# A change to a kernel

A Trainium2 kernel in raw Bass. Each change is traced through the code before it is run; then its result is given, and at the end why.

## The inputs

From the reference program:

~~~python
kernel_name = 'mk_decoder_postln_d2_seqx_r4_038e91'
~~~

The reference program's inputs, by name, type and shape:

~~~text
x: float32 [32, 256, 256]
ctx_1024: float32 [32, 77, 256]
mask_BxS2_ik0: int32 [32, 77]
L0_attn_Wq: float32 [256, 256]
L0_attn_bq: float32 [256]
L0_attn_Wk: float32 [256, 256]
L0_attn_bk: float32 [256]
L0_attn_Wv: float32 [256, 256]
L0_attn_bv: float32 [256]
L0_attn_Wo: float32 [256, 256]
L0_attn_bo: float32 [256]
L0_xattn_w_q: float32 [256, 256]
L0_xattn_w_kv: float32 [256, 512]
L0_xattn_w_proj: float32 [256, 256]
L0_xattn_b_proj: float32 [256]
L0_xattn_g_x: float32 [256]
L0_xattn_b_x: float32 [256]
L0_xattn_g_kv: float32 [256]
L0_xattn_b_kv: float32 [256]
L0_ffn_attn_mask: bool [1024, 1024]
L0_ffn_Wg: float32 [256, 16]
L0_ffn_Wq: float32 [16, 256, 64]
L0_ffn_bq: float32 [16, 64]
L0_ffn_Wkv: float32 [16, 256, 128]
L0_ffn_bkv: float32 [16, 128]
L0_ffn_Wo: float32 [16, 64, 256]
L0_ffn_bo: float32 [256]
L0_ffn_ln_g: float32 [256]
L0_ffn_ln_b: float32 [256]
L1_attn_g: float32 [256]
L1_attn_W_in: float32 [1024, 256]
L1_attn_W_out: float32 [256, 512]
L1_attn_conv_w: float32 [512, 4]
L1_attn_conv_b: float32 [512]
L1_attn_W_x: float32 [33, 512]
L1_attn_W_dt: float32 [512, 1]
L1_attn_b_dt: float32 [512]
L1_attn_A_log: float32 [512, 16]
L1_attn_D: float32 [512]
L1_xattn_Wq: float32 [256, 256]
L1_xattn_bq: float32 [256]
L1_xattn_Wk: float32 [256, 256]
L1_xattn_bk: float32 [256]
L1_xattn_Wv: float32 [256, 256]
L1_xattn_bv: float32 [256]
L1_xattn_Wo: float32 [256, 256]
L1_xattn_bo: float32 [256]
L1_ffn_w_gate: float32 [1024, 256]
L1_ffn_w_up: float32 [1024, 256]
L1_ffn_w_down: float32 [256, 1024]
~~~

## The kernel

This version passes the check below. Parts that the changes do not touch are left out, as marked.

~~~python
import concourse.bass as bass
from concourse import mybir
from contextlib import ExitStack
fp32 = mybir.dt.float32
bf16 = mybir.dt.bfloat16
i32 = mybir.dt.int32
ALU = mybir.AluOpType
ACT = mybir.ActivationFunctionType
AX = mybir.AxisListType
P = 128
B = 32
S = 256
D = 256
T = S // P
C = D // P
# ... lines 16 to 29 left out
    def sb(self, name, shape, dt=fp32):
        return self.ctx.enter_context(self.nc.sbuf_tensor(f"{self.name}_{name}", shape, dt))
    def ps(self, name, shape, dt=fp32):
        return self.ctx.enter_context(self.nc.psum_tensor(f"{self.name}_{name}", shape, dt))
    def sem(self, name):
        return self.nc.alloc_semaphore(name=f"{self.name}_{name}")
    def block(self):
        return self.ctx.enter_context(self.nc.Block())
class Chain:
    def __init__(self, eng, sem, per_turn):
        self.eng, self.sem, self.per_turn, self.done, self.turn = eng, sem, per_turn, 0, None
    def begin(self, turn):
        assert self.turn is None
        self.base, self.turn, self.n = self.done, turn, 0
    def end(self, turns):
        assert self.n == self.per_turn, (self.n, self.per_turn)
        self.done, self.turn = self.base + turns * self.per_turn, None
    def mark(self, ins):
        ins.then_inc(self.sem, 1)
        if self.turn is None:
            self.done += 1
        else:
            self.n += 1
    def wait(self):
        if self.turn is None:
            self.eng.wait_ge(self.sem, self.done)
        else:
            self.eng.wait_ge(self.sem, self.turn * self.per_turn + (self.base + self.n))
    def __call__(self, ins):
        self.mark(ins)
        self.wait()
def in_turns(eng, step, turns, per, around, link=None):
# ... lines 62 to 87 left out
        link(v.scalar_tensor_tensor(out=rest[:, :] if k == 1 else out[:, :], in0=parts[:, k, :],
                                    scalar=pick[:, k:k + 1], in1=rest[:, :], op0=ALU.mult, op1=ALU.add))
# ... lines 90 to 92 left out
        self.ident = st.sb("ident", [P, P])
# ... lines 94 to 105 left out
def linear_attention(nc, x_in, x_out, wqT, bq, wkvT, bkv, woT, bo, ident_d, blocks_d):
    PER = 4
# ... lines 108 to 112 left out
    with Stage(nc, "la") as st:
        sb, ps, sem = st.sb, st.ps, st.sem
        ident = sb("ident", [P, P])
# ... lines 116 to 148 left out
        w_loaded = sem("w_loaded")
        x_loaded = [sem(f"x_loaded{b}") for b in range(PER)]
        y_stored = [sem(f"y_stored{p}") for p in range(2)]
        xT_made, xT_copied = sem("xT_made"), sem("xT_copied")
# ... lines 153 to 157 left out
        proj_made, res_added = sem("proj_made"), sem("res_added")
        var_ready, rstd_ready, y_ready = sem("var_ready"), sem("rstd_ready"), sem("y_ready")
        dve_chain, pool_chain = sem("dve_chain"), sem("pool_chain")
        block = st.block()
        loads = ((ident[:, :], ident_d), (blocks[:, :], blocks_d),
                 (wq[:, :, :], wqT.rearrange("(c p) f -> p c f", p=P)),
                 (wkv[:, :, :], wkvT.rearrange("(c p) f -> p c f", p=P)),
                 (wo[:, :, :], woT.rearrange("(c p) f -> p c f", p=P)),
                 (bq_c[:, :], bq),
                 (bkv_r[:, :], bkv.partition_broadcast(P)),
# ... lines 168 to 304 left out
        def _(dve):
# ... lines 306 to 309 left out
            def residual(j, b):
                p = b % 2
                dve.wait_ge(proj_made, number(j, b) + 1)
                dve.wait_ge(biased, number(j, b) + 1)
                dve.tensor_tensor(r[:, p], pY[:, :, :], x[:, b], ALU.add).then_inc(res_added, 1)
                dve.wait_ge(res_added, number(j, b) + 1)
                for t in range(T):
                    last = dve.bn_stats(stats[:, p, t, :], r[:, p, t, :])
                link(last)
                dve.memset(spacer[:, :], 0.0)
                for t in range(T):
                    last = dve.bn_aggr(mv[:, p, t, :], stats[:, p, t, :])
                last.then_inc(var_ready, 1)
# ... lines 323 to 360 left out
def cross_attention(nc, name, x_in, x_out, ctx_d, wq_d, wkv_d, wo_d, bo_d, ident_d, heads_d,
# ... lines 362 to 370 left out
    with Stage(nc, name) as st:
        sb, ps, sem = st.sb, st.ps, st.sem
        ident = sb("ident", [P, P])
# ... lines 374 to 434 left out
        w_loaded, setup_done = sem("w_loaded"), sem("setup_done")
        x_loaded = [sem(f"x_loaded{b}") for b in range(4)]
        c_loaded = [sem(f"c_loaded{b}") for b in range(4)]
        y_stored = [sem(f"y_stored{p}") for p in range(2)]
        n_var, n_rstd_ready, n_ready = sem("n_var"), sem("n_rstd_ready"), sem("n_ready")
        xT_made, xT_copied, cT_made, cT_copied = sem("xT_made"), sem("xT_copied"), sem("cT_made"), sem("cT_copied")
# ... lines 441 to 448 left out
        oT_made, oT_ready, proj_made, res_added = sem("oT_made"), sem("oT_ready"), sem("proj_made"), sem("res_added")
        var_ready, rstd_ready, y_ready = sem("var_ready"), sem("rstd_ready"), sem("y_ready")
# ... lines 451 to 455 left out
        loads = [(ident[:, :], ident_d), (head_of[:, :], heads_d),
# ... lines 457 to 464 left out
        def batches(eng, batch, link=None):
# ... lines 466 to 472 left out
        def _(sp):
            for dst, src in loads:
                sp.dma_start(dst, src).then_inc(w_loaded, 16)
            def load_x(b, at):
                sp.dma_start(x[:, b], batch_tiles(x_in, at)).then_inc(x_loaded[b], 16)
# ... lines 478 to 651 left out
        def _(act):
# ... lines 653 to 723 left out
            def norm_apply(j, b):
# ... lines 725 to 728 left out
                act.activation(cn[:, p, :], cx[:, b, :], ACT.Identity, bias=n_shift[0:CTX, p, T:T + 1],
                               scale=n_rstd[0:CTX, p, T:T + 1]).then_inc(n_ready, 1)
# ... lines 731 to 826 left out
        def _(dve):
# ... lines 828 to 871 left out
            def residual(j, b):
                p = b % 2
                dve.wait_ge(proj_made, number(j, b) + 1)
                dve.wait_ge(bias_added, number(j, b) + 1)
                if not (type(j) is int and j == 0 and b < 2):
                    dve.wait_ge(y_ready, number(j, b) - 1)
                link(dve.tensor_tensor(r[:, p], pG[0][:, :].rearrange("p (t d) -> p t d", t=T), x[:, b], ALU.add))
                dve.sem_inc(res_added, 1)
            def moments(j, b):
                p = b % 2
                for t in range(T):
                    last = dve.bn_stats(stats[:, p, t, :], r[:, p, t, :])
                link(last)
                dve.memset(spacer[:, :], 0.0)
                for t in range(T):
                    last = dve.bn_aggr(mv[:, p, t, :], stats[:, p, t, :])
                last.then_inc(var_ready, 1)
# ... lines 889 to 912 left out
def cross_attention_in_halves(nc, name, x_in, x_out, ctx_d, wq_d, wkv_d, wo_d, bo_d, ident_d, heads_d,
# ... lines 914 to 923 left out
    with Stage(nc, name) as st:
        sb, ps, sem = st.sb, st.ps, st.sem
        ident = sb("ident", [P, P])
# ... lines 927 to 989 left out
        w_loaded, setup_done = sem("w_loaded"), sem("setup_done")
        x_loaded = [sem(f"x_loaded{b}") for b in range(4)]
        c_loaded = [sem(f"c_loaded{b}") for b in range(4)]
        y_stored = [sem(f"y_stored{p}") for p in range(2)]
        n_var, n_rstd_ready, n_ready = sem("n_var"), sem("n_rstd_ready"), sem("n_ready")
        xT_made, xT_copied, cT_made, cT_copied = sem("xT_made"), sem("xT_copied"), sem("cT_made"), sem("cT_copied")
# ... lines 996 to 1004 left out
        oT_made, oT_ready, proj_made, res_added = sem("oT_made"), sem("oT_ready"), sem("proj_made"), sem("res_added")
        var_ready, rstd_ready, y_ready = sem("var_ready"), sem("rstd_ready"), sem("y_ready")
# ... lines 1007 to 1011 left out
        loads = [(ident[:, :], ident_d), (head_of[:, :], heads_d),
# ... lines 1013 to 1020 left out
        def batches(eng, batch, link=None):
# ... lines 1022 to 1028 left out
        def _(sp):
            for dst, src in loads:
                sp.dma_start(dst, src).then_inc(w_loaded, 16)
            def load_x(b, at):
                sp.dma_start(x[:, b], batch_tiles(x_in, at)).then_inc(x_loaded[b], 16)
# ... lines 1034 to 1216 left out
        def _(act):
# ... lines 1218 to 1289 left out
            def norm_apply(j, b):
# ... lines 1291 to 1294 left out
                act.activation(cn[:, p, :], cx[:, b, :], ACT.Identity, bias=n_shift[0:CTX, p, T:T + 1],
                               scale=n_rstd[0:CTX, p, T:T + 1]).then_inc(n_ready, 1)
# ... lines 1297 to 1395 left out
        def _(dve):
# ... lines 1397 to 1446 left out
            def residual(j, b):
                p = b % 2
                dve.wait_ge(proj_made, number(j, b) + 1)
                dve.wait_ge(bias_added, number(j, b) + 1)
                if not (type(j) is int and j == 0 and b < 2):
                    dve.wait_ge(y_ready, number(j, b) - 1)
                link(dve.tensor_tensor(r[:, p], pG[0][:, :].rearrange("p (t d) -> p t d", t=T), x[:, b], ALU.add))
                dve.sem_inc(res_added, 1)
            def moments(j, b):
                p = b % 2
                for t in range(T):
                    last = dve.bn_stats(stats[:, p, t, :], r[:, p, t, :])
                link(last)
                dve.memset(spacer[:, :], 0.0)
                for t in range(T):
                    last = dve.bn_aggr(mv[:, p, t, :], stats[:, p, t, :])
                last.then_inc(var_ready, 1)
# ... lines 1464 to 1493 left out
def expert_attention(nc, x_in, x_out, wg_d, wq_d, wkv_d, wo_d, bqkv_d, bo_d, ln_d, ident_d, iota_d, posmask_d,
# ... lines 1495 to 1499 left out
    WS = 4
    PER = 7
# ... lines 1502 to 1506 left out
    with Stage(nc, "ea") as outer:
        ident = outer.sb("ident", [P, P])
# ... lines 1509 to 1521 left out
        w_loaded = [outer.sem(f"w_loaded{q}") for q in range(WS)]
# ... lines 1523 to 1539 left out
        with Stage(nc, "route") as st:
# ... lines 1541 to 1563 left out
            x_loaded = [sem(f"x_loaded{g}") for g in range(NG)]
# ... lines 1565 to 1567 left out
            sel_ready, slots_made, slots_copied, chain = sem("sel_ready"), sem("slots_made"), sem("slots_copied"), sem("chain")
            block = st.block()
            loads = [(ident[:, :], ident_d), (wg[:, :, :], wg_d.rearrange("(c p) e -> p c e", p=P)),
# ... lines 1571 to 1695 left out
        with Stage(nc, "expert") as st:
# ... lines 1697 to 1713 left out
            out_made, out_copied, chain = sem("out_made"), sem("out_copied"), sem("chain")
# ... lines 1715 to 1846 left out
        with Stage(nc, "scatter") as st:
# ... lines 1848 to 1864 left out
            py = [ps(f"py{k}", [P, 2, D]) for k in range(2)]
            y_stored = sem("y_stored")
            slots_ready, turn_made, turn_copied, y_made = sem("slots_ready"), sem("turn_made"), sem("turn_copied"), sem("y_made")
            res_added, biased, var_ready = sem("res_added"), sem("biased"), sem("var_ready")
            rstd_ready, shift_ready = sem("rstd_ready"), sem("shift_ready")
            z_ready, scaled, r2_added, y_ready = sem("z_ready"), sem("scaled"), sem("r2_added"), sem("y_ready")
            chain, pool_chain = sem("chain"), sem("pool_chain")
# ... lines 1872 to 1909 left out
            def _(act):
# ... lines 1911 to 1919 left out
                def normalise(out, src, n, which, ready):
                    for t in range(2):
                        at = 2 * which + t
                        last = act.activation(out[:, t, :], src[:, t, :], ACT.Identity, bias=shift[:, n % 2, at:at + 1],
                                              scale=rstd[:, n % 2, at:at + 1])
# ... lines 1925 to 1964 left out
            def _(dve):
                def moments(src, n, which):
                    for t in range(2):
                        last = dve.bn_stats(stats[:, which, t, :], src[:, t, :])
                    link(last)
                    dve.memset(spacer[:, :], 0.0)
                    for t in range(2):
                        last = dve.bn_aggr(mv[:, n % 2, 2 * which + t, :], stats[:, which, t, :])
                    return last
                def first(k):
                    dve.wait_ge(y_made, k + 1)
                    at_least(dve, z_ready, k - R + 1)
                    dve.tensor_tensor(r[:, k % R], py[k % 2][:, :, :], pair_tiles(k), ALU.add).then_inc(res_added, 1)
                def second(k):
                    dve.wait_ge(scaled, k + 1)
# ... lines 1980 to 1984 left out
                for k in range(BUNDLES + 1):
# ... lines 1986 to 1989 left out
                    if k < NU:
                        dve.wait_ge(res_added, k + 1)
# ... lines 1992 to 2000 left out
                    if k < BUNDLES:
                        last.then_inc(var_ready, 1)
def mamba(nc, x_in, x_out, ct_dram, g_d, win_d, wout_d, conv_d, wx_d, dtp_d, alog_d, ident_d):
    DI = wout_d.shape[0]
    IC = DI // P
    N = alog_d.shape[2]
    GB = 2
    NG = B // GB
    TT = GB * T
    GS = GB * S
# ... lines 2011 to 2014 left out
    with Stage(nc, "ma") as st:
        sb, ps, sem = st.sb, st.ps, st.sem
        ident = sb("ident", [P, P])
        twice = sb("twice", [P, P])
        skip = sb("skip", [P, IC, P])
        gain = sb("gain", [P, C])
        win = sb("win", [P, C, 2 * DI])
        wout = sb("wout", [P, IC, D])
        wx = sb("wx", [P, IC, 2 * N + 1])
        wx_cols = sb("wx_cols", [P, IC, 2 * N + 1])
        ones = sb("ones", [1, P])
        conv = sb("conv", [P, IC, 5])
        dtp = sb("dtp", [P, 3, IC])
        A = sb("A", [P, IC, N])
# ... lines 2029 to 2039 left out
        xnT = sb("xnT", [P, C, GS])
        xc = sb("xc", [P, 2, IC, GS])
        sz = sb("sz", [P, 2, TT, DI])
        dt = sb("dt", [P, 2, IC, GS])
        b_t = sb("b_t", [P, 2, TT, N])
        ct = sb("ct", [P, GS])
# ... lines 2046 to 2048 left out
        uT = sb("uT", [P, 2, TT, DI])
        bu = sb("bu", [P, 2, TT, DI])
# ... lines 2051 to 2054 left out
        gT = sb("gT", [P, TT, DI])
# ... lines 2056 to 2060 left out
        rstd = sb("rstd", [P, TT])
        y = sb("y", [P, TT, D])
# ... lines 2063 to 2069 stand in the diff
        tap_ready = sem("tap_ready")
        xT_made, xT_copied, in_made, conv_done = sem("xT_made"), sem("xT_copied"), sem("in_made"), sem("conv_done")
        z_made, z_copied, silu_done, sz_ready = sem("z_made"), sem("z_copied"), sem("silu_done"), sem("sz_ready")
# ... lines 2073 to 2078 left out
        a_ready, scanned, multiplied = sem("a_ready"), sem("scanned"), sem("multiplied")
        summed, gated, yv_made, yv_copied, out_made = sem("summed"), sem("gated"), sem("yv_made"), sem("yv_copied"), sem("out_made")
# ... lines 2081 to 2090 stand in the diff
            return sum(n for k, n in table.items() if k <= s)
        def groups(eng, group, link=None, turns=NG // 2 - 1):
# ... lines 2093 to 2107 left out
        def _(sp):
            def load_x(g):
                sp.dma_start(x[:, :, :], xf_in[g]).then_inc(x_loaded, 16)
            def load_xr(g):
                sp.dma_start(xr[:, :, :], xf_in[g]).then_inc(xr_loaded, 16)
# ... lines 2113 to 2116 left out
            def store_c(g, par):
                sp.wait_ge(ct_copied, g + 1)
                sp.dma_start(ct_dram[par], ct[0:2 * N + 1, :]).then_inc(ct_stored, 16)
            def store_y(g, half):
                sp.wait_ge(y_ready, 2 * g + (half + 1))
                sp.dma_start(xf_out[g][:, 2 * half:2 * half + 2, :], y[:, 2 * half:2 * half + 2, :]).then_inc(y_stored, 16)
            def group(g, par, first, last):
                for s in range(N):
                    if s == 1 and not last and not (type(g) is int and g + 2 >= NG):
                        sp.wait_ge(xT_made, 2 * g + 4)
                        load_x(g + 2)
# ... lines 2128 to 2136 left out
                    sp.wait_ge(multiplied, K * g + (IC * s + 12))
                    if s + 4 < N:
# ... lines 2139 to 2149 stand in the diff
            for s in range(4):
                load_c(0, 0, s)
# ... lines 2152 to 2154 left out
            sp.wait_ge(y_stored, 16 * (2 * NG + 2))
        @block.tensor
        def _(pe):
            def turn_x(n, c):
                if c == 0:
                    pe.wait_ge(rdiag_ready, n + 1)
                if not (type(n) is int and n == 0):
                    pe.wait_ge(z_copied if c else uT_copied, 4 * n)
                for t in range(TT):
                    last = pe.matmul(pm[c][:, t * P:(t + 1) * P], x[:, t, c * P:(c + 1) * P], rdiag[:, t, :],
                                     start=True, stop=True)
                last.then_inc(xT_made, 1)
            def project_x(n, f, c):
                if c == 0:
                    if f > 0:
                        pe.wait_ge(conv_done, IC * n + f)
                    else:
                        pe.wait_ge(xT_copied, 2 * n + 2)
                last = pe.matmul(pm[0][:, :], win[:, c, f * P:(f + 1) * P], xnT[:, c, :], start=(c == 0), stop=(c == C - 1))
                if c == C - 1:
                    last.then_inc(in_made, 1)
            def project_z(n, t, c, first):
# ... lines 2177 to 2184 stand in the diff
                        pe.wait_ge(y_ready, 2 * n - 2)
                last = pe.matmul(pm[1][:, :], xnT[:, c, t * P:(t + 1) * P], win[:, c, DI:2 * DI], start=(c == 0), stop=(c == C - 1))
                if c == C - 1:
                    last.then_inc(z_made, 1)
            def parameters(n, par, c):
                if c == 0:
                    pe.wait_ge(silu_done, n + 1)
                last = pe.matmul(pm[0][0:2 * N + 1, :], wx[:, c, :], xc[:, par, c, :], start=(c == 0), stop=(c == IC - 1))
                if c == IC - 1:
                    last.then_inc(ct_made, 1)
            def spread_l(n):
                pe.wait_ge(ct_copied, n + 1)
                pe.matmul(pm[0][:, :], ones[:, :], ct[0:1, :], start=True, stop=True).then_inc(l_made, 1)
            def turn_b(n):
                pe.wait_ge(l_used, 2 * n + 2)
                for t in range(TT):
                    last = pe.transpose(pm[0][:, t * P:(t + 1) * P], ct[:, t * P:(t + 1) * P], ident[:, :])
# ... lines 2202 to 2234 left out
            def turn_gated(g, t, prep):
                if t == 0:
                    pe.wait_ge(gated, TT * g + 2 * TT)
                    if prep:
                        pe.wait_ge(xT_copied, 2 * g + 6)
                    elif prep is False:
                        pe.wait_ge(z_copied, TT * g + 2 * TT)
# ... lines 2242 to 2246 left out
            def project_out(g, t, piece):
                if t == 0 and piece == 0:
                    pe.wait_ge(yv_copied, TT * g + TT)
                    pe.wait_ge(xr_loaded, 16 * g + 16)
                if t == 2 and piece == 0:
                    pe.wait_ge(y_ready, 2 * g + 1)
# ... lines 2253 to 2266 left out
            def group(g, par, first, last):
                n, prep = g + 1, not last
                done = 0
                for s in range(N):
                    for c in range(IC):
# ... lines 2272 to 2282 left out
                        if 1 <= s < 1 + IC and c == 3 and prep:
                            for k in range(C):
                                project_x(n, s - 1, k)
# ... lines 2286 to 2297 left out
                        if (s, c) in Z and prep:
# ... lines 2299 to 2313 stand in the diff
            turn_b(0)
# ... lines 2315 to 2319 left out
            pe.wait_ge(y_ready, 2 * NG - 2)
# ... lines 2321 to 2324 left out
                    project_out(NG - 1, t, piece)
# ... lines 2326 to 2336 stand in the diff
                    act.activation(square[:, t, :], x[:, t, :], ACT.Square, accum_out=ssq[:, t:t + 1]).then_inc(ssq_ready, 1)
# ... lines 2338 to 2346 stand in the diff
            def silu_z(g, par):
                act.wait_ge(z_copied, TT * g + TT)
                act.activation(sz[:, par], sz[:, par], ACT.Silu).then_inc(sz_ready, 1)
            def copy_parameters(n):
                act.wait_ge(ct_made, n + 1)
                act.wait_ge(ct_stored, 16 * n + 16)
                act.activation(ct[0:2 * N + 1, :], pm[0][0:2 * N + 1, :], ACT.Copy).then_inc(ct_copied, 1)
            def copy_b(n, par):
                act.wait_ge(b_made, n + 1)
                act.activation(b_t[:, par], pm[0][:, :].rearrange("p (t k) -> p t k", t=TT)[:, :, 1:N + 1], ACT.Copy).then_inc(b_copied, 1)
            def step_size(n, par, half):
                if half == 0:
                    act.wait_ge(l_made, n + 1)
                    if not (type(n) is int and n == 0):
# ... lines 2361 to 2365 left out
            def step_exp(n, half):
                act.wait_ge(l_used, 2 * n + (half + 1))
                act.activation(av[:, 2 * half:2 * half + 2, :], av[:, 2 * half:2 * half + 2, :], ACT.Exp, scale=-1.0).then_inc(w_ready, 1)
# ... lines 2369 to 2371 left out
            def copy_uT(n, par, c):
                act.wait_ge(uT_made, IC * n + (c + 1))
                act.activation(uT[:, par, :, c * P:(c + 1) * P], pm[0][:, :].rearrange("p (t d) -> p t d", t=TT),
                               ACT.Copy).then_inc(uT_copied, 1)
            def copy_gated(g, t):
                act.wait_ge(yv_made, TT * g + (t + 1))
                act.activation(yv[:, :, t * P:(t + 1) * P], pm[1][:, :].rearrange("p (c t) -> p c t", c=IC),
                               ACT.Copy).then_inc(yv_copied, 1)
# ... lines 2380 to 2387 left out
            def decay(g, par, s):
                for c in range(IC):
# ... lines 2390 to 2392 left out
                    act.activation(a[:, s % 2, c, :].rearrange("p (b t) -> p b t", b=GB)[:, :, 1:S],
                                   dt[:, par, c, :].rearrange("p (b t) -> p b t", b=GB)[:, :, 1:S],
                                   ACT.Exp, scale=A[:, c, s:s + 1]).then_inc(a_ready, 1)
            SQUARES = {2: (0, 1), 3: (2,), 4: (3,)}
            def group(g, par, first, last):
                n, prep, np_ = g + 1, not last, 1 - par
                ahead = not (type(g) is int and g + 2 >= NG)
                for s in range(N):
# ... lines 2401 to 2441 left out
                    if s == 9 and prep:
                        step_exp(n, 1)
                    if s == 10 and prep:
                        step_log(n, 0)
                    if s == 13 and prep:
# ... lines 2447 to 2474 stand in the diff
            groups(act, group, turns=NG // 2 - 2)
# ... lines 2476 to 2478 left out
        def _(pool):
            link = Chain(pool, pool_chain, 2 * (2 + 2))
# ... lines 2481 to 2484 left out
            def rms_diagonal(n):
                link.wait()
                if not (type(n) is int and n == 0):
# ... lines 2488 to 2496 left out
            def scale_tile(g, par, s):
# ... lines 2498 to 2501 left out
                pool.tensor_tensor(bu[:, s % 2, t, :], uT[:, par, t, :],
                                   b_t[:, par, t, s:s + 1].broadcast_to([P, DI]), ALU.mult).then_inc(pool_tile_ready, 1)
# ... lines 2504 to 2506 left out
            def rstd_of(g, half):
                k = slice(2 * half, 2 * half + 2)
                pool.wait_ge(var_ready, 2 * g + (half + 1))
# ... lines 2510 to 2512 left out
            def group(g, par, first, last):
                n, prep = g + 1, not last
                ahead = not (type(g) is int and g + 2 >= NG)
# ... lines 2516 to 2528 left out
            pool.memset(eps6[:, :], 1e-6 * D)
# ... lines 2530 to 2536 stand in the diff
            rms_diagonal(0)
# ... lines 2538 to 2543 left out
                rstd_of(NG - 1, half)
# ... lines 2545 to 2553 stand in the diff
                    link.wait()
                last = dve.scalar_tensor_tensor(out=out[:, :, k:S], in0=src[:, :, 0:S - k], scalar=conv[:, f, 3 - k:4 - k],
                                                in1=out[:, :, k:S], op0=ALU.mult, op1=ALU.add)
                if k < 3:
                    link.mark(last)
                else:
                    last.then_inc(conv_done, 1)
# ... lines 2561 to 2574 left out
            def step_input(n, par, c):
                dve.wait_ge(dt_ready, IC * n + (c + 1))
                dve.tensor_tensor(u[:, c, :], dt[:, par, c, :], xc[:, par, c, :], ALU.mult).then_inc(u_ready, 1)
# ... lines 2578 to 2591 left out
            def gate(g, par, t):
# ... lines 2593 to 2595 left out
                dve.tensor_tensor(gT[:, t, :], py[:, t, :], sz[:, par, t, :], ALU.mult).then_inc(gated, 1)
# ... lines 2597 to 2602 left out
            def y_var(g, half):
# ... lines 2604 to 2607 left out
                last.then_inc(var_ready, 1)
            def finish(g, t):
                if t % 2 == 0:
                    dve.wait_ge(rstd_ready, 2 * g + (t // 2 + 1))
                    dve.wait_ge(y_stored, 32 * g + 16 * (t // 2 + 1))
                last = dve.tensor_scalar(y[:, t, :], pm[1][:, (t % 2) * D:(t % 2 + 1) * D], mv[:, t, 0:1], rstd[:, t:t + 1],
                                         ALU.subtract, ALU.mult)
                if t % 2 == 1:
                    last.then_inc(y_ready, 1)
# ... lines 2617 to 2619 left out
            def group(g, par, first, last):
                n, prep, ahead = g + 1, not last, not (type(g) is int and g + 2 >= NG)
                for s in range(N):
                    for c in range(IC):
# ... lines 2624 to 2626 left out
                        if 2 <= s < 2 + IC and c in (1, 2) and prep:
                            for k in ((1,), (2, 3))[c - 1]:
                                convolve(n, 1 - par, s - 2, k)
# ... lines 2630 to 2641 left out
                        if prep and (s, c) in INPUTS:
                            step_input(n, 1 - par, INPUTS[s, c])
# ... lines 2644 to 2655 stand in the diff
                last = dve.tensor_scalar(skip[:, c, :], ident[:, :], dtp[:, 2, c:c + 1], None, ALU.mult)
            link(last)
            dve.sem_inc(setup_done, 1)
            dve.sem_inc(bu_turned, 2 * IC)
            dve.sem_inc(scanned, 8)
# ... lines 2661 to 2667 stand in the diff
                lost_part(0, half)
                for c in (2 * half, 2 * half + 1):
# ... lines 2670 to 2681 left out
def bit_ffn(nc, x_in, x_out, weights_ahead):
    ident, wgu_f, wd_f, wsum, I = (weights_ahead.ident, weights_ahead.wgu_f, weights_ahead.wd_f, weights_ahead.wsum,
                                   weights_ahead.I)
    IC = I // P
    ROUND = 12582912.0
    FLOOR = 1e-5
    NT = 2 * B
    XB = 8
    BT = 2 * XB
    with Stage(nc, "ff") as st:
        sb, ps, sem = st.sb, st.ps, st.sem
# ... lines 2693 to 2712 left out
        hunit = sb("hunit", [P, 4])
        hscale = sb("hscale", [P, 4])
# ... lines 2715 to 2720 stand in the diff
        veps = sb("veps", [P, 4])
        rstd = sb("rstd", [P, 4])
        y = sb("y", [P, 2, T, D])
        pgate, pup = ps("pgate", [P, I]), ps("pup", [P, I])
        px, ph, pd = ps("px", [P, T, C, P]), ps("ph", [P, IC, P]), ps("pd", [P, 512])
        ones_ready, wtotal_made, wmean_ready, w_ready = sem("ones_ready"), sem("wtotal_made"), sem("wmean_ready"), sem("w_ready")
        x_loaded = [sem(f"x_loaded{b}") for b in range(XB)]
        y_stored = [sem(f"y_stored{p}") for p in range(2)]
        xs_ready, fgu_ready, xr_ready, w_clipped = sem("xs_ready"), sem("fgu_ready"), sem("xr_ready"), sem("w_clipped")
# ... lines 2730 to 2736 stand in the diff
        AROUND = (-2, -1, 0, 1, 2, 3, 4)
        def lead(slot, *slots):
            for n in slots:
                slot(n % 2, *[divmod(n + d, BT) if n + d >= 0 else None for d in AROUND])
        def tiles(eng, slot, link=None):
            def step(*around):
                slot((around[2][1]) % 2, *around)
            in_turns(eng, step, TURNS, BT, AROUND, link)
            for n in (NT, NT + 1):
                slot(n % 2, *[divmod(n + d, BT) if n + d < NT else None for d in AROUND])
        def count(tile):
            j, k = tile
            return BT * j + (k + 1)
# ... lines 2750 to 2756 left out
        def _(sp):
            for b in range(XB):
                sp.dma_start(x[:, b], batch_tiles(x_in, b)).then_inc(x_loaded[b], 16)
# ... lines 2760 to 2766 stand in the diff
                    store(j, b)
                    sp.dma_start(x[:, b], batch_tiles(x_in, XB * j + (b + XB))).then_inc(x_loaded[b], 16)
            for b in range(XB):
                store(TURNS - 1, b)
            for p in range(2):
                sp.wait_ge(y_stored[p], 16 * (B // 2 + 1))
        @block.tensor
        def _(pe):
            def is_first(tile):
                return type(tile[0]) is int and tile == (0, 0)
# ... lines 2777 to 2783 left out
                                         wgu[:, m, c, half * 512:(half + 1) * 512], start=(c == 0), stop=(c == C - 1))
                last.then_inc(done, 1)
# ... lines 2786 to 2792 stand in the diff
                    last = pe.matmul(pd[:, 0:D], hT[:, k % 2, c, :], wd[:, c, :], start=(c == 0), stop=(c == IC - 1))
                last.then_inc(down_made, 1)
# ... lines 2795 to 2800 left out
            def turn_h(tile):
                k = tile[1]
                pe.wait_ge(hr_ready, count(tile))
# ... lines 2804 to 2806 left out
            def slot(odd, n_2, n_1, n, n1, n2, n3, n4):
                if n1 is not None:
                    if not odd or n1[1] % 2 == 0:
                        pe.wait_ge(xT_copied, batch_count(n1))
                    pe.wait_ge(g_ready, count(n1))
# ... lines 2812 to 2814 left out
                if n1 is not None:
                    pe.wait_ge(h_ready, count(n1))
# ... lines 2817 to 2822 left out
            pe.matmul(pd[:, 0:3], ones[:, :], wsum[:, :], start=True, stop=True).then_inc(wtotal_made, 1)
# ... lines 2824 to 2827 left out
        def _(act):
            def gate(tile):
                k = tile[1]
                if k % 2 == 0:
# ... lines 2832 to 2837 stand in the diff
                act.activation(hr[:, k % 2], h[:, k % 2], ACT.Copy, scale=hscale[:, k % 4:k % 4 + 1],
                               bias=ROUND).then_inc(hr_ready, 1)
            def scale_x(tile):
# ... lines 2841 to 2843 left out
                for t in range(T):
                    last = act.activation(xr[:, t], x[:, m % XB, t], ACT.Copy, scale=xscale[:, m % 4, t:t + 1], bias=ROUND)
                last.then_inc(xr_ready, 1)
            def copy_h(tile):
                k = tile[1]
                act.wait_ge(hT_made, count(tile))
                act.activation(hT[:, k % 2], ph[:, :, :], ACT.Copy, bias=-ROUND).then_inc(hT_copied, 1)
            def copy_x(tile):
                k = tile[1]
                act.wait_ge(xT_made, batch_count(tile))
                act.activation(xT[:, k // 2 % 2], px[:, :, :, :], ACT.Copy, bias=-ROUND).then_inc(xT_copied, 1)
# ... lines 2855 to 2860 stand in the diff
                    scale_h(n)
# ... lines 2862 to 2865 left out
            def weight(m):
                w, q = weights[m]
                act.wait_ge(w_clipped, m + 1)
# ... lines 2869 to 2874 stand in the diff
            lead(slot, -1)
# ... lines 2876 to 2878 left out
        def _(pool):
# ... lines 2880 to 2884 left out
            def factor_d(tile):
# ... lines 2886 to 2891 stand in the diff
                pool.wait_ge(var_ready, count(tile))
                if k % 2 == 0:
                    pool.wait_ge(y_stored[b % 2], 16 * (XB // 2) * j + 16 * (b // 2 + 1))
                link(pool.tensor_tensor(veps[:, q:q + 1], mv[:, q, 1:2], eps[:, :], ALU.add))
                link(pool.tensor_tensor(rstd[:, q:q + 1], veps[:, q:q + 1], minus_half[:, :], ALU.pow))
                pool.tensor_tensor(pool_spacer[:, :], eps[:, :], eps[:, :], ALU.add)
# ... lines 2898 to 2903 stand in the diff
                    finish(n_2)
                if not odd and n4 is not None:
                    factors_x(n4)
# ... lines 2907 to 2912 stand in the diff
        @block.vector
        def _(dve):
            def unit_and_scale(unit, scale, top):
                link(dve.tensor_scalar(unit, top, FLOOR, 1.0 / 127.0, ALU.max, ALU.mult))
                return dve.reciprocal(scale, unit)
            def top_x(tile):
                j, k = tile
                m = k // 2
                dve.wait_ge(x_loaded[m], 16 * j + 16)
                link(dve.tensor_reduce(xtop[:, m % 4], x[:, m], AX.X, ALU.max, apply_absolute_value=True))
                unit_and_scale(xunit[:, m % 4], xscale[:, m % 4], xtop[:, m % 4]).then_inc(xs_ready, 1)
            def hidden(tile):
                k = tile[1]
                q = k % 4
                dve.wait_ge(g_ready, count(tile) + 1)
                dve.wait_ge(up_made, count(tile))
                link(dve.scalar_tensor_tensor(out=h[:, k % 2], in0=pup[:, :], scalar=fgu[:, k // 2 % 4, k % 2, 1:2], in1=g[:, k % 2],
                                              op0=ALU.mult, op1=ALU.mult))
# ... lines 2931 to 2945 stand in the diff
            def slot(odd, n_2, n_1, n, n1, n2, n3, n4):
# ... lines 2947 to 2956 stand in the diff
                dve.tensor_scalar(w, w, ROUND - 1.0, ROUND + 1.0, ALU.max, ALU.min).then_inc(w_clipped, 1)
            dve.memset(ones[:, :], 1.0).then_inc(ones_ready, 1)
            dve.wait_ge(wtotal_made, 1)
            link(dve.tensor_scalar(wmean[:, :], pd[:, 0:3], 1.0 / (I * D), FLOOR, ALU.mult, ALU.max))
# ... lines 2961 to 2968 stand in the diff
            lead(slot, -2, -1)
            weight(2)
# ... lines 2971 to 3003 left out
    src = {name: _np.asarray(a) for name, a in inputs.items()}
# ... lines 3005 to 3053 left out
~~~

## The check

Each version is built for the chip and then run in the instruction-level simulator with its race detector on. The run must end, and the outputs must be finite and agree with the reference within bounds. A version can fail by a data race, a semaphore race, a deadlock, NaN or inf, wrong values, a read of memory that it has not written, or a refusal by the build. The simulator fills memory that was never written with NaN and refuses most reads of bytes that still belong to an earlier tile.

## Change 1, to the kernel above

~~~diff
--- before.py
+++ after.py
@@ -2063,7 +2063,7 @@
         py = ps("py", [P, TT, DI])
         pbu = [ps(f"pbu{k}", [P, GS]) for k in range(2)]
         pm = [ps(f"pm{k}", [P, GS]) for k in range(2)]
-        w_loaded, x_loaded, xr_loaded, y_stored = sem("w_loaded"), sem("x_loaded"), sem("xr_loaded"), sem("y_stored")
+        first_loaded, win_loaded, late_loaded, x_loaded, xr_loaded, y_stored = sem("first_loaded"), sem("win_loaded"), sem("late_loaded"), sem("x_loaded"), sem("xr_loaded"), sem("y_stored")
         ct_stored = sem("ct_stored")
         c_loaded = [sem(f"c_loaded{k}") for k in range(4)]
         setup_done, ssq_ready, rdiag_ready = sem("setup_done"), sem("ssq_ready"), sem("rdiag_ready")
@@ -2081,10 +2081,12 @@
         var_ready, rstd_ready, y_ready = sem("var_ready"), sem("rstd_ready"), sem("y_ready")
         act_chain, dve_chain, pool_chain = sem("act_chain"), sem("dve_chain"), sem("pool_chain")
         block = st.block()
-        loads = [(ident[:, :], ident_d), (gain[:, :], g_d), (win[:, :, :], win_d.rearrange("(c p) f -> p c f", p=P)),
-                 (wout[:, :, :], wout_d.rearrange("(c p) f -> p c f", p=P)),
-                 (wx_cols[:, :, :], wx_d.rearrange("(c p) f -> p c f", p=P)),
-                 (conv[:, :, :], conv_d), (dtp[:, :, :], dtp_d), (A[:, :, :], alog_d)]
+        first_loads = [(ident[:, :], ident_d), (A[:, :, :], alog_d), (gain[:, :], g_d)]
+        late_loads = [(conv[:, :, :], conv_d), (dtp[:, :, :], dtp_d),
+                      (wx_cols[:, :, :], wx_d.rearrange("(c p) f -> p c f", p=P)),
+                      (wout[:, :, :], wout_d.rearrange("(c p) f -> p c f", p=P))]
+        first_x = [pm[0], pbu[0], pbu[1], py[:, 0, :]]
+        first_z = [pm[1], py[:, 1, :], py[:, 2, :], py[:, 3, :]]
         DVE_TILES = {1: 1, 7: 2, 8: 1, 9: 1, 10: 1, 15: 1}
         POOL_TILES = {2: 1, 3: 1, 4: 1, 5: 1, 6: 1, 9: 1, 10: 1, 11: 1}
         def tiles_until(table, s):
@@ -2139,11 +2141,14 @@
                         load_c(g, par, s + 4)
                     elif not last:
                         load_c(g + 1, 1 - par, s + 4 - N)
-            for dst, src in loads:
-                sp.dma_start(dst, src).then_inc(w_loaded, 16)
+            load_x(0)
+            for dst, src in first_loads:
+                sp.dma_start(dst, src).then_inc(first_loaded, 16)
+            sp.dma_start(win[:, :, :], win_d.rearrange("(c p) f -> p c f", p=P)).then_inc(win_loaded, 16)
+            for dst, src in late_loads:
+                sp.dma_start(dst, src).then_inc(late_loaded, 16)
             sp.sem_inc(y_stored, 32)
             sp.sem_inc(ct_stored, 16)
-            load_x(0)
             sp.wait_ge(xT_made, 2)
             load_x(1)
             store_c(0, 0)
@@ -2177,8 +2182,6 @@
                 if c == 0:
                     if t > 0:
                         pe.wait_ge(z_copied, TT * n + t)
-                    elif type(n) is int and n == 0:
-                        pe.wait_ge(xT_copied, 2)
                     elif first:
                         pe.wait_ge(z_copied, TT * n)
                     else:
@@ -2299,15 +2302,20 @@
                             project_z(n, *Z[s, c], first)
                         if (s, c) in U and prep:
                             turn_u(n, U[s, c])
-            pe.wait_ge(w_loaded, 16 * len(loads))
-            pe.wait_ge(setup_done, 1)
             for c in range(C):
                 turn_x(0, c)
+            pe.wait_ge(xT_copied, 2)
+            pe.wait_ge(win_loaded, 16)
             for f in range(IC):
                 for c in range(C):
-                    project_x(0, f, c)
+                    last = pe.matmul(first_x[f][:, :], win[:, c, f * P:(f + 1) * P], xnT[:, c, :], start=(c == 0), stop=(c == C - 1))
+                last.then_inc(in_made, 1)
+            for t in range(TT):
                 for c in range(C):
-                    project_z(0, f, c, True)
+                    last = pe.matmul(first_z[t][:, :], xnT[:, c, t * P:(t + 1) * P], win[:, c, DI:2 * DI], start=(c == 0), stop=(c == C - 1))
+                last.then_inc(z_made, 1)
+            pe.wait_ge(setup_done, 2)
+            pe.wait_ge(late_loaded, 16 * len(late_loads))
             for c in range(IC):
                 parameters(0, 0, c)
             spread_l(0)
@@ -2326,11 +2334,11 @@
         @block.scalar
         def _(act):
             link = Chain(act, act_chain, 0)
-            def copy_z(n, par, t):
+            def copy_z(n, par, t, src=pm[1]):
                 if t == 0 and not (type(n) is int and n < 2):
                     act.wait_ge(gated, TT * n)
                 act.wait_ge(z_made, TT * n + (t + 1))
-                act.activation(sz[:, par, t, :], pm[1][:, :], ACT.Copy).then_inc(z_copied, 1)
+                act.activation(sz[:, par, t, :], src[:, :], ACT.Copy).then_inc(z_copied, 1)
             def squares(n, tiles):
                 act.wait_ge(x_loaded, 16 * n + 16)
                 for t in tiles:
@@ -2338,9 +2346,9 @@
             def copy_xT(n, c):
                 act.wait_ge(xT_made, 2 * n + (c + 1))
                 act.activation(xnT[:, c, :], pm[c][:, :], ACT.Copy, scale=gain[:, c:c + 1]).then_inc(xT_copied, 1)
-            def first_tap(n, par, f):
+            def first_tap(n, par, f, src=pm[0]):
                 act.wait_ge(in_made, IC * n + (f + 1))
-                act.activation(xc[:, par, f, :], pm[0][:, :], ACT.Identity, bias=conv[:, f, 4:5], scale=conv[:, f, 3:4]).then_inc(tap_ready, 1)
+                act.activation(xc[:, par, f, :], src[:, :], ACT.Identity, bias=conv[:, f, 4:5], scale=conv[:, f, 3:4]).then_inc(tap_ready, 1)
             def silu_x(n, par):
                 act.wait_ge(conv_done, IC * n + IC)
                 act.activation(xc[:, par], xc[:, par], ACT.Silu).then_inc(silu_done, 1)
@@ -2447,28 +2455,31 @@
                         copy_z(n, np_, 1)
                     if s == 14 and prep:
                         copy_uT(n, np_, 1)
-            act.wait_ge(w_loaded, 16 * len(loads))
             act.preload_act_table_set("natural_log_exp_and_others")
+            act.wait_ge(first_loaded, 16 * len(first_loads))
             link(act.activation(A[:, :, :], A[:, :, :], ACT.Exp))
             link(act.activation(A[:, :, :], A[:, :, :], ACT.Copy, scale=-1.0))
             squares(0, range(TT))
             act.wait_ge(setup_done, 1)
             for c in range(C):
                 copy_xT(0, c)
-            for t in range(TT):
-                first_tap(0, 0, t)
-                copy_z(0, 0, t)
-            squares(1, range(TT))
+            act.wait_ge(late_loaded, 16 * len(late_loads))
+            for f in range(IC):
+                first_tap(0, 0, f, first_x[f])
+            for t in range(2):
+                copy_z(0, 0, t, first_z[t])
             silu_x(0, 0)
+            for t in range(2, TT):
+                copy_z(0, 0, t, first_z[t])
             act.preload_act_table_set("natural_log_exp_and_others")
             copy_parameters(0)
             for half in range(2):
                 step_size(0, 0, half)
+                step_exp(0, half)
             copy_b(0, 0)
             for half in range(2):
-                step_exp(0, half)
-            for half in range(2):
                 step_log(0, half)
+            squares(1, range(TT))
             for c in range(IC):
                 copy_uT(0, 0, c)
             scale_b(0, 0, 0)
@@ -2530,7 +2541,7 @@
             pool.memset(eps5[:, :], LN_EPS)
             pool.memset(ones[:, :], 1.0)
             link(pool.memset(minus_half[:, :], -0.5))
-            pool.wait_ge(w_loaded, 16 * len(loads))
+            pool.wait_ge(first_loaded, 16 * len(first_loads))
             pool.sem_inc(multiplied, 2 * IC)
             pool.sem_inc(summed, 2 * IC)
             rms_of(0)
@@ -2545,9 +2556,9 @@
         @block.vector
         def _(dve):
             link = Chain(dve, dve_chain, 2 * (2 + 2 * IC + 2))
-            def convolve(n, par, f, k):
+            def convolve(n, par, f, k, bank=pm[0]):
                 out = xc[:, par, f, :].rearrange("p (b t) -> p b t", b=GB)
-                src = pm[0][:, :].rearrange("p (b t) -> p b t", b=GB)
+                src = bank[:, :].rearrange("p (b t) -> p b t", b=GB)
                 if k == 1:
                     dve.wait_ge(tap_ready, IC * n + (f + 1))
                 else:
@@ -2644,12 +2655,13 @@
                         scan(g, s, c)
                         if c < DVE_TILES.get(s + 1, 0):
                             scale_tile(g, par, s + 1, c)
+            dve.memset(ct[:, :], 0.0)
             for p in range(2):
-                dve.memset(a[:, p], 0.0)
-            dve.memset(ct[:, :], 0.0)
-            dve.wait_ge(w_loaded, 16 * len(loads))
+                dve.memset(a[:, p, :, :].rearrange("p c (b t) -> p c b t", b=GB)[:, :, :, 0:1], 0.0)
+            dve.wait_ge(first_loaded, 16 * len(first_loads))
+            dve.tensor_scalar(gain[:, :], gain[:, :], float(D) ** 0.5, None, ALU.mult).then_inc(setup_done, 1)
             dve.tensor_scalar(twice[:, :], ident[:, :], 2.0, None, ALU.mult)
-            link(dve.tensor_scalar(gain[:, :], gain[:, :], float(D) ** 0.5, None, ALU.mult))
+            dve.wait_ge(late_loaded, 16 * len(late_loads))
             dve.tensor_copy(wx[:, :, 0:1], wx_cols[:, :, 2 * N:2 * N + 1])
             dve.tensor_copy(wx[:, :, 1:2 * N + 1], wx_cols[:, :, 0:2 * N])
             for c in range(IC):
@@ -2661,7 +2673,7 @@
             dve.sem_inc(gated, TT)
             for f in range(IC):
                 for k in range(1, 4):
-                    convolve(0, 0, f, k)
+                    convolve(0, 0, f, k, first_x[f])
             for half in range(2):
                 one_plus(0, half)
             for half in range(2):
@@ -2715,6 +2727,7 @@
         fd = sb("fd", [P, 4])
         hr = sb("hr", [P, 2, I])
         hT = sb("hT", [P, 2, IC, P], bf16)
+        scaled = sb("scaled", [P, 2, D])
         r = sb("r", [P, 4, D])
         stats = sb("stats", [P, 4, 6])
         mv = sb("mv", [P, 4, 2])
@@ -2730,7 +2743,7 @@
         xT_made, xT_copied = sem("xT_made"), sem("xT_copied")
         gate_made, up_made, g_ready, h_ready, hs_ready = sem("gate_made"), sem("up_made"), sem("g_ready"), sem("h_ready"), sem("hs_ready")
         fd_ready, hr_ready, hT_made, hT_copied = sem("fd_ready"), sem("hr_ready"), sem("hT_made"), sem("hT_copied")
-        down_made, res_added, var_ready, y_ready = sem("down_made"), sem("res_added"), sem("var_ready"), sem("y_ready")
+        down_made, d_scaled, r_ready, var_ready, y_ready = sem("down_made"), sem("d_scaled"), sem("r_ready"), sem("var_ready"), sem("y_ready")
         chain, pool_chain = sem("chain"), sem("pool_chain")
         block = st.block()
         TURNS = NT // BT
@@ -2760,7 +2773,7 @@
             for p in range(2):
                 sp.sem_inc(y_stored[p], 16)
             def store(j, b):
-                sp.wait_ge(y_ready, BT * j + (2 * (b + 1) + 4))
+                sp.wait_ge(y_ready, BT * j + 2 * (b + 1))
                 sp.dma_start(batch_tiles(x_out, XB * j + b), y[:, b % 2]).then_inc(y_stored[b % 2], 16)
             with sp.Fori(0, TURNS - 1) as j:
                 for b in range(XB):
@@ -2786,7 +2799,7 @@
             def down(tile):
                 k = tile[1]
                 pe.wait_ge(hT_copied, count(tile))
-                pe.wait_ge(res_added, count(tile))
+                pe.wait_ge(d_scaled, count(tile))
                 if is_first(tile):
                     pe.wait_ge(w_ready, 3)
                 for c in range(IC):
@@ -2832,6 +2845,12 @@
                     act.wait_ge(fgu_ready, batch_count(tile))
                 act.wait_ge(gate_made, count(tile))
                 act.activation(g[:, k % 2], pgate[:, :], ACT.Silu, scale=fgu[:, k // 2 % 4, k % 2, 0:1]).then_inc(g_ready, 1)
+            def scale_down(tile):
+                k = tile[1]
+                act.wait_ge(down_made, count(tile))
+                act.wait_ge(fd_ready, count(tile))
+                act.wait_ge(r_ready, count(tile))
+                act.activation(scaled[:, k % 2], pd[:, 0:D], ACT.Copy, scale=fd[:, k % 4:k % 4 + 1]).then_inc(d_scaled, 1)
             def scale_h(tile):
                 k = tile[1]
                 act.wait_ge(hs_ready, count(tile))
@@ -2855,6 +2874,8 @@
             def slot(odd, n_2, n_1, n, n1, n2, n3, n4):
                 if n1 is not None:
                     gate(n1)
+                if n_2 is not None:
+                    scale_down(n_2)
                 if odd and n3 is not None:
                     scale_x(n3)
                 if n is not None:
@@ -2869,6 +2890,7 @@
                 act.activation(q, w, ACT.Copy, bias=-ROUND).then_inc(w_ready, 1)
             act.activation(warm[:, :], wsum[:, 0:1], ACT.Silu)
             act.sem_inc(g_ready, 1)
+            act.sem_inc(d_scaled, 1)
             weight(0)
             lead(slot, -4, -3, -2)
             weight(1)
@@ -2886,6 +2908,10 @@
                 k = tile[1] % 4
                 pool.wait_ge(hs_ready, count(tile))
                 pool.tensor_tensor(fd[:, k:k + 1], hunit[:, k:k + 1], wmean[:, 2:3], ALU.mult).then_inc(fd_ready, 1)
+            def residual(tile):
+                k = tile[1]
+                pool.wait_ge(d_scaled, count(tile) + 1)
+                pool.tensor_tensor(r[:, k % 4, :], scaled[:, k % 2], x[:, k // 2, k % 2, :], ALU.add).then_inc(r_ready, 1)
             def finish(tile):
                 j, k = tile
                 q, b = k % 4, k // 2
@@ -2898,6 +2924,8 @@
                 pool.tensor_scalar(y[:, b % 2, k % 2, :], r[:, q, :], mv[:, q, 0:1], rstd[:, q:q + 1],
                                    ALU.subtract, ALU.mult).then_inc(y_ready, 1)
             def slot(odd, n_2, n_1, n, n1, n2, n3, n4):
+                if n_2 is not None:
+                    residual(n_2)
                 if n is not None:
                     factor_d(n)
                 if n_2 is not None:
@@ -2907,6 +2935,7 @@
             link = Chain(pool, pool_chain, 2 * BT)
             pool.memset(eps[:, :], LN_EPS)
             link(pool.memset(minus_half[:, :], -0.5))
+            pool.sem_inc(r_ready, 2)
             pool.wait_ge(wmean_ready, 1)
             lead(slot, -4, -3, -2, -1)
             tiles(pool, slot, link)
@@ -2931,15 +2960,9 @@
                 dve.sem_inc(h_ready, 1)
                 link(dve.tensor_reduce(htop[:, q:q + 1], h[:, k % 2], AX.X, ALU.max, apply_absolute_value=True))
                 unit_and_scale(hunit[:, q:q + 1], hscale[:, q:q + 1], htop[:, q:q + 1]).then_inc(hs_ready, 1)
-            def residual(tile):
-                j, k = tile
-                q = k % 4
-                dve.wait_ge(down_made, count(tile))
-                dve.wait_ge(fd_ready, count(tile))
-                dve.wait_ge(y_ready, count(tile))
-                link(dve.scalar_tensor_tensor(out=r[:, q, :], in0=pd[:, 0:D], scalar=fd[:, q:q + 1],
-                                              in1=x[:, k // 2, k % 2, :], op0=ALU.mult, op1=ALU.add))
-                dve.sem_inc(res_added, 1)
+            def moments(tile):
+                q = tile[1] % 4
+                dve.wait_ge(r_ready, count(tile) + 2)
                 link(dve.bn_stats(stats[:, q, :], r[:, q, :]))
                 dve.memset(spacer[:, :], 0.0)
                 dve.bn_aggr(mv[:, q, :], stats[:, q, :]).then_inc(var_ready, 1)
@@ -2947,10 +2970,10 @@
                 if n is not None:
                     hidden(n)
                 if n_2 is not None:
-                    residual(n_2)
+                    moments(n_2)
                 if not odd and n4 is not None:
                     top_x(n4)
-            link = Chain(dve, chain, 6 * BT)
+            link = Chain(dve, chain, 5 * BT)
             def weight(m):
                 w, _ = weights[m]
                 link(dve.tensor_scalar(w, w, wscale[:, m:m + 1], ROUND, ALU.mult, ALU.add))
@@ -2961,8 +2984,6 @@
             dve.sem_inc(wmean_ready, 1)
             link(dve.reciprocal(wscale[:, :], wmean[:, :]))
             dve.sem_inc(h_ready, 1)
-            dve.sem_inc(res_added, 1)
-            dve.sem_inc(y_ready, 4)
             weight(0)
             lead(slot, -4, -3)
             weight(1)
~~~

### Trace

1. The hunks, in order.
- Mamba semaphores: `w_loaded` becomes `first_loaded`, `win_loaded` and `late_loaded`.
- Mamba lists: `first_x = [pm[0], pbu[0], pbu[1], py[:, 0, :]]` and `first_z = [pm[1], py[:, 1..3, :]]`, eight PSUM banks in all.
- SP: `load_x(0)` goes first, then the loads in three classes.
- `project_z`: the branch for `n == 0` goes.
- PE prelude: the waits move; x and z matmuls go into the eight banks.
- ACT: `copy_z` and `first_tap` take a source; the prelude is reordered and `squares(1)` comes later.
- Pool: waits on `first_loaded`.
- DVE: `convolve` takes a bank; the memset of `a` shrinks to column 0; `setup_done` now reaches 2.
- FFN: new `scaled` [P,2,D]; `res_added` becomes `d_scaled` and `r_ready`; `y_ready` loses its 4 pre-increments. The residual splits into ACT `scale_down`, Pool `residual` and DVE `moments`; the chain count goes from 6 to 5 per tile.

2. Load semaphores. Three DMAs share `first_loaded`, and every waiter asks for 16*3 = 48, the full total, so a partial count cannot satisfy it. `late_loaded` is waited at 64 for four DMAs, `win_loaded` at 16 for one. ACT reads `A` after 48 and `conv`/`dtp` after 64. DVE reads `gain` and `ident` after 48, and `wx_cols` and `dtp` after 64. PE reads `win` after 16. PE reads `wout` only after its own wait for 64.

3. Does PE read `x` and `rdiag` too early now that its first waits are gone? `turn_x(0, 0)` waits `rdiag_ready` >= 1. Pool makes that after `first_loaded` and after the squares, which `squares` gates by `x_loaded` >= 16. So `x` and `ident` are ordered through ACT and Pool. Closed.

4. Bank shapes. `copy_z` moves `pm[1]` (GS = 2*256 = 512 columns) into a row of `sz` of width DI, so DI = 512, IC = 4 and TT = 4. Each `first_x` and `first_z` entry is one 2 KiB bank. `pm` 2, `pbu` 2 and `py` 4 make eight, each named once. Every group starts with `start=(c == 0)` in a bank of its own, so no flag clears another group's bits.

5. Bank order. `pm[0]` and `pm[1]` hold the turned x until `copy_xT`; PE waits `xT_copied` >= 2 before rewriting. `first_tap(0,0,f)` waits `in_made` >= f+1, and DVE reads the bank after `tap_ready` >= f+1, so ACT and DVE are never on it together. `copy_z` waits `z_made` >= t+1.

6. When does PE next write these banks? `parameters(0,...)` waits `silu_done` >= 1. ACT issues it after `conv_done` >= 4, so taps and convolutions on `pm[0]`, `pbu` and `py[:, 0]` are over. `py[:, 2]` and `py[:, 3]` are copied after the silu, so `silu_done` does not cover them. `spread_l(0)` waits `ct_copied` >= 1, and `copy_parameters` follows those copies on ACT, a strict FIFO engine by the Trainium skill's PSUM page. The later work on `py` comes behind that wait. `pm[1]` is rewritten by `turn_x(1, 1)` after `z_copied` >= 4. Closed.

7. The removed branch of `project_z` served `n == 0` only; the prelude replaces it, and group 0 calls n = 1 with `z_copied` >= 4 when `first`.

8. `setup_done`. ACT wants 1, supplied by the `gain` instruction on completion; `ct` and `a` were memset before it on DVE. PE wants 2, supplied after `link(last)`, hence after `wx` and `skip`. Both increments come from DVE, and the second waits for the chain, so 1 can only mean `gain`. `gain` no longer marks the chain, and outside a turn `done` counts marks, so the count agrees.

9. `a` column 0. `decay` writes `[:, :, 1:S]` per batch; the memset covers `0:1` for both b, all c, both p. Together every column is written before the scan. The pattern has partition, 4, 2, 1, which is a plain strided write.

10. ACT prelude order. `step_exp(0, 0)` now comes before `step_size(0, 0, 1)` and waits `l_used` >= 1. The increment of `l_used` is in left-out lines. Pool cannot read the PSUM row. Were DVE the source, it would have to increment before `one_plus(0, half)`, since nothing stands between the convolutions and that call. `step_size` on ACT is the reader of `pm[0]`, and its half 0 precedes `step_exp(0, 0)`. The printed lines show no cycle. `turn_b` needs `l_used` >= 2, met before `copy_b`.

11. `squares(1)` later: it needs `x_loaded` >= 32, which SP issues after `xT_made` >= 2. `x` is not replaced again until `xT_made` >= 4, which needs the second diagonal and so these squares. `ssq` from group 0 was consumed before `rdiag_ready` 1. Closed.

12. FFN counts, with tile n and count n+1. `d_scaled` starts at 1, so `down(n)` waiting n+1 means tile n-1 has left `pd`. Tile 0 passes on the pre-increment, and `w_ready` >= 3 orders it after the DVE read of `pd[:, 0:3]`. `r_ready` starts at 2, so `scale_down(n)` waiting n+1 means residual n-2 is done, which frees `scaled[n % 2]`. Tiles 0 and 1 pass. Pool waits n+2 on `d_scaled` (tile n scaled); DVE waits n+3 on `r_ready` (tile n added). Tile 63: 64, 64, 65, 66, all reachable.

13. Reuse of quarters. `factor_d(n)` overwrites `fd` of n-4 after Pool has passed `residual(n-2)`, so ACT has finished reading. `r[n % 4]` is rewritten by Pool after its own `finish(n-4)`; the chain waits in `finish(n-3)` lie between, and `finish(n-4)` waited `var_ready` for the DVE read. `mv[q]`: DVE's wait for residual n puts it after `finish(n-4)` on Pool. The lost `y_ready` wait is thus covered. `finish` reads Pool's own `r` after `var_ready`, which passed through `r_ready`, so the Q7 cores need no extra wait.

14. `y_ready` without 4. `store` now waits BT*j + 2*(b+1), exactly two finishes per batch. Its other known waiter, the DVE residual, is gone. Replacing `x[:, b]` after the store's wait follows Pool's residual reads.

15. Chain: hidden 3, `moments` 1, and `top_x` 2 per two tiles make 5 per tile, as `5 * BT`. Pool keeps 2.

16. Cycle in the FFN slots? ACT slot n runs `gate(n+1)`, then `scale_down(n-2)`, then `scale_h(n)`. The stall would come if `down(n-2)` sat behind `turn_h(n)` on PE, or `copy_h(n-2)` behind `scale_down(n-2)` on ACT. Both placements are in left-out lines. Pool's `factor_d(n-2)` is two slots earlier, and residual n-4 likewise, so the printed waits close no cycle.

17. Legality: ACT Copy with a per-partition `scale` already stands in `scale_h`; Pool's operands are all SBUF. `scaled` adds 2 KiB per partition; the total cannot be formed.

18. Weighing: no fault shows in the printed lines. The riskiest access is the early use of `py[:, 2]` and `py[:, 3]`, closed by `pe.wait_ge(ct_copied, n + 1)`. The remaining doubt is the unseen slot order of step 16. The forecast is a pass.

Verdict before the run: it passes the check (chance of passing: 85 in 100).

### Result

The version passed the check. It also gave the right result on a Trainium2 chip.

## Why change 1 passed

A near version deadlocked:

~~~text
DeadlockException: Deadlock detected!
simulate(): machine quiescent with 55 timeline(s) still parked — deadlock:
  core 0 I-24692: parked on SemWait { wait: SyncWait { sync_type: semaphore, id: 123, ant_name: Some("ff_h_ready"), wait_mode: sem_ge_imm, wait_value: Some(10), wait_reg: None }, receive_overhead_ns: 29 }
  core 0 I-26
~~~

From that version to this one:

~~~diff
--- before.py
+++ after.py
@@ -2774,5 +2774,5 @@
                 sp.sem_inc(y_stored[p], 16)
             def store(j, b):
-                sp.wait_ge(y_ready, BT * j + (2 * (b + 1) + 4))
+                sp.wait_ge(y_ready, BT * j + 2 * (b + 1))
                 sp.dma_start(batch_tiles(x_out, XB * j + b), y[:, b % 2]).then_inc(y_stored[b % 2], 16)
             with sp.Fori(0, TURNS - 1) as j:
~~~

The easiest place to break was the count in `store`. The change drops `dve.sem_inc(y_ready, 4)` because the DVE residual no longer waits on `y_ready`. Only Pool's `finish` now raises it, twice per batch, so `sp.wait_ge(y_ready, BT * j + 2 * (b + 1))` matches exactly.

The near version kept `+ 4`. Its `store(0, 0)` needs 6, meaning tiles 0 to 5 finished. Tile 4 is batch 2, and `finish` first waits for `y_stored[0]` to reach 32: 16 from the start, 16 from that same store. `y_ready` stops at 4 and the two wait on each other.

The message agrees. Pool stands in `finish` of tile 4, so `residual` of tile 5 never runs. DVE stops in `moments` of tile 5, after `hidden` of tile 7. `h_ready` is then 1 + 8 = 9, and the parked wait wants 10, likely PE's `pe.wait_ge(h_ready, count(n1))` for tile 9.

The deciding rule comes from the code: a store may wait only for finishes that do not need that store.

The trace in hindsight. The forecast was right. Step 14 decided it: it counts two finishes per batch against the new `store` wait. It did not follow the loop through `y_stored`, which is where the near version stops. Step 10 rested on a guess about who increments `l_used`, and step 16 on left-out PE and ACT slot lines. The passing run settles both against a deadlock in the simulator, and the chip run also gave the right result.

To carry over. When a semaphore's starting increment is removed, recompute every remaining wait on it, and follow each one through the buffer-free semaphore that its waiter signals: a leftover offset larger than the buffers allow closes a cycle.
